# A change to a kernel

A Trainium2 kernel in raw Bass. Each change is traced through the code before it is run; then its result is given, and at the end why.

## The inputs

From the reference program:

~~~python
kernel_name = 'mk_adaln_ffn_d1_seqx_r2_a35757'
_drawn_inputs = setup_inputs
def setup_inputs(seed: int=0):
    np.random.seed(seed)
    _w = jnp.asarray
    def _rec_inputs():
        import jax
        import jax.numpy as jnp
        _rk = jax.random.key(seed)
        x = 0.5 + 0.2887 * jax.random.normal(jax.random.fold_in(_rk, 1), (8, 1024, 512), jnp.float32)
        _lenS = 1024 - jax.random.randint(jax.random.fold_in(_rk, 7), (8,), 0, max(1, 1024 // 4) + 1, jnp.int32)
        _lenS2 = 1024 - jax.random.randint(jax.random.fold_in(_rk, 8), (8,), 0, max(1, 1024 // 4) + 1, jnp.int32)
        condB_zX = jax.random.uniform(jax.random.fold_in(_rk, 11), (8,), jnp.float32, 0.0, 0.983423)
        condB_zY = jax.random.uniform(jax.random.fold_in(_rk, 12), (8,), jnp.float32, 0.0, 0.979075)
        condB_zR = jax.random.uniform(jax.random.fold_in(_rk, 13), (8,), jnp.float32, 0.0, 0.9968)
        return (x, condB_zX, condB_zY, condB_zR)
    x, condB_zX, condB_zY, condB_zR = _rec_inputs()
    def _L0_cond_setup():
        import jax, jax.numpy as jnp
        import numpy as np
        key = jax.random.key(seed)
        k1, k2, k3, k4 = jax.random.split(key, 4)
        B, H, W = (64, 512, 512)
        return {'y': jax.random.uniform(k1, (B, H, W), dtype=jnp.float32), 'zX': jax.random.uniform(k2, (B, 1), dtype=jnp.float32), 'zY': jax.random.uniform(k3, (B, 1), dtype=jnp.float32), 'zR': jax.random.uniform(k4, (B, 1), dtype=jnp.float32), 'dx': 1, 'dy': 1}
    _L0_cond_all = _L0_cond_setup()
    _L0_cond_in = {k: v for k, v in _L0_cond_all.items() if k in ()}
    del _L0_cond_all
    def _L0_ffn_setup():
        import jax, jax.numpy as jnp
        import numpy as np
        LORA_DIM = 16
        LORA_TOKEN_INDEX = 1
        B, S, D, H = (4, 1024, 512, 2048)
        key = jax.random.key(seed)
        ks = jax.random.split(key, 6)
        x = jax.random.normal(ks[0], (B, S, D), dtype=jnp.float32)
        W1 = jax.random.normal(ks[1], (H, D), dtype=jnp.float32) * 0.02
        b1 = jnp.zeros((H,), dtype=jnp.float32)
        W2 = jax.random.normal(ks[2], (D, H), dtype=jnp.float32) * 0.02
        b2 = jnp.zeros((D,), dtype=jnp.float32)
        scale = jnp.asarray(0.001, dtype=jnp.float32)
        return {'x': x, 'W1': W1, 'b1': b1, 'W2': W2, 'b2': b2, 'scale': scale}
    _L0_ffn_all = _L0_ffn_setup()
    _L0_ffn_in = {k: v for k, v in _L0_ffn_all.items() if k in ('W1', 'b1', 'W2', 'b2', 'scale')}
    del _L0_ffn_all
    return {'x': x, 'condB_zX': condB_zX, 'condB_zY': condB_zY, 'condB_zR': condB_zR, 'L0_ffn_W1': _L0_ffn_in['W1'], 'L0_ffn_b1': _L0_ffn_in['b1'], 'L0_ffn_W2': _L0_ffn_in['W2'], 'L0_ffn_b2': _L0_ffn_in['b2'], 'L0_ffn_scale': _L0_ffn_in['scale']}
def setup_inputs(seed=0):
    import zlib
    import numpy as np
    out = dict(_drawn_inputs(seed))
    spreads = {'L0_ffn_b1': (0.0, 0.1), 'L0_ffn_b2': (0.0, 0.1)}
    factors = {'condB_zR': 3.461}
    for name, (base, spread) in spreads.items():
        noise = np.random.default_rng([zlib.crc32(name.encode()), seed]).standard_normal(out[name].shape)
        drawn = base * np.exp(spread * noise) if base else spread * noise
        out[name] = jnp.asarray(drawn.astype(out[name].dtype))
    for name, factor in factors.items():
        out[name] = (out[name] * factor).astype(out[name].dtype)
    return out
~~~

## The kernel

This version passes the check below. Parts that the changes do not touch are left out, as marked.

~~~python
import concourse.bass as bass
from concourse import mybir
from contextlib import ExitStack
def adaln_ffn_kernel(nc: bass.Bass, xT, xs, x, xn, pk, w1, w2, b2, out):
    f32 = mybir.dt.float32
    f32r = mybir.dt.float32r
    ALU = mybir.AluOpType
    ACT = mybir.ActivationFunctionType
    B, S, D = 8, 1024, 512
    NK, NI = 16, 8
    EP = nc.dram_tensor("ep_scratch", (B * 8, D), f32, kind="Internal").ap()
    UV = nc.dram_tensor("uv_scratch", (NI, 2, 128, 512), f32, kind="Internal").ap()
    TD = nc.dram_tensor("td_scratch", (NI, 128, 512), f32, kind="Internal").ap()
    ctx = ExitStack()
    with ctx:
        def sb(name, shape, dt=f32):
            return ctx.enter_context(nc.sbuf_tensor(name, shape, dt))
        def sems(names):
# ... lines 19 to 25 stand in the diff
            SA = early.enter_context(nc.sbuf_tensor("SA", [128, 4, 16], f32))
            tb0 = early.enter_context(nc.sbuf_tensor("tb0", [128, 4, 16], f32))
            s0 = early.enter_context(nc.sbuf_tensor("s0", [128, 5, 2, 512], f32))
        W2l = sb("W2l", [128, NK, 512], f32r)
        W2h = sb("W2h", [128, NK, 512], f32r)
        yh0 = sb("yh0", [128, 5, 2, 512], f32r)
        yl0 = sb("yl0", [128, 5, 2, 512], f32r)
# ... lines 33 to 42 left out
        R1 = sb("R1", [128, 2, 4, 256])
        Ts = sb("Ts", [128, 4, 256])
        UVs = sb("UVs", [128, 4, 512])
        W2s = sb("W2s", [128, 2, 512])
        xr = sb("xr", [128, 4, 512])
        EB1 = sb("EB1", [128, 256])
        EB2 = sb("EB2", [128, 4, 128])
        PK = sb("PK", [128, 160])
        XS = sb("XS", [128, 6, 18])
# ... lines 52 to 54 left out
        zc = sb("zc", [128, 2, B + 1])
        po = [ctx.enter_context(nc.psum_tensor(f"po{t}", [128, 512], f32)) for t in range(4)]
        ph = [ctx.enter_context(nc.psum_tensor(f"ph{t}", [128, 512], f32)) for t in range(4)]
# ... lines 58 to 64 left out
        s_wz, s_on, s_sel, s_dg, s_zc, s_nw, s_na, s_nm, s_ep = sems("s_wz s_on s_sel s_dg s_zc s_nw s_na s_nm s_ep")
        s_row, s_de, s_sten, s_plain, s_fold1, s_nb = sems("s_row s_de s_sten s_plain s_fold1 s_nb")
        s_p1, s_p2, s_p6, s_p5, s_p3, s_p7, s_p4 = sems("s_p1 s_p2 s_p6 s_p5 s_p3 s_p7 s_p4")
        s_l2E, s_l2L = sems("s_l2E s_l2L")
        s_cpP, s_cpU, s_cpV, s_c11, s_c22, s_c21 = sems("s_cpP s_cpU s_cpV s_c11 s_c22 s_c21")
        s_actE, s_actL, s_ghE, s_ghL, s_glE, s_glL = sems("s_actE s_actL s_ghE s_ghL s_glE s_glL")
        s_outer, s_w1hB, s_w1hT, s_w1hQ = sems("s_outer s_w1hB s_w1hT s_w1hQ")
        s_w1lB, s_w1lT, s_w1lQ, s_top0, s_top1, s_top3 = sems("s_w1lB s_w1lT s_w1lQ s_top0 s_top1 s_top3")
# ... lines 73 to 84 stand in the diff
        d_U, d_V, d_o = sems("d_U0 d_U1"), sems("d_V0 d_V1"), sems("d_o0 d_o1 d_o2 d_o3")
        def pairs(b, i):
            return 8 * b + i + 1
# ... lines 88 to 98 stand in the diff
            return 22 * b + 11 * h + i + t + 1
        def tiles2(b, n):
            return 16 * b + n + 1
        def slot2(b, n):
# ... lines 103 to 114 left out
        def evs(b, h, t):
            return 8 * b + 4 * h + t + 1
        def half_of(b, i):
            return 16 * (4 * (b - 1) + i // 2 + 1)
# ... lines 119 to 129 stand in the diff
        def four(a):
            return a.rearrange("p (c s) -> p c s", c=4)
        def flat(a):
            return a.rearrange("p a q -> p (a q)")
        def ytile(n):
            return (y1, y2)[n // 4][:, :, 128 * (n % 4):128 * (n % 4) + 128]
        def x_at(b, n):
            x_ = Xs[8 if b else n]
            return [x_[:, r:r + 4, c:c + 128] for r, c in ((1, 1), (0, 1), (2, 1), (1, 0), (1, 2))]
        def sums_at(b, n):
            pair = SS if b else s0[:, n - 1 if n < 4 else n - 3, :, :]
            return four(pair[:, 0, :]), four(pair[:, 1, :])
        def x_done(b, n):
            return (d_x[8], 16 * (8 * b + n - 7)) if b else (d_x[n], 16)
# ... lines 144 to 149 stand in the diff
            return yl0[:, s, :, :] if s < 5 else yl1[:, s - 5, :, :]
        def pair_at(b, h, i):
            return (i + 6) % 8 if (b, h) == (0, 1) else i
        def tile_of(b, h, i, lt):
# ... lines 154 to 156 left out
        def raw_at(i):
            return UVs[:, 2 * (i % 2):2 * (i % 2) + 2, :] if i in (2, 3, 6, 7) else R1[:, i % 2, :, :]
# ... lines 159 to 163 left out
        def rows2_done(b, j):
            if b:
                return d_e2, 16 * (4 * b + j - 2)
            return ((s_rows2, 1), (d_f1, 16), (d_f2, 16), (d_e2, 16))[j]
        def bank_of(b, h, i, lt):
            if h == 0:
                return ph[i % 2 if lt else 2 + i % 2]
            return ph[i % 4 if lt else (i + 2) % 4]
        block = ctx.enter_context(nc.Block())
        @block.sync
        def _(e):
            def load_X(b, n):
                if (b, n) > (1, 0):
                    pb, pn = (b, n - 1) if n else (b - 1, 7)
                    e.wait_ge(s_mul, at_mul(pb, pn))
                    e.wait_ge(s_mt, at_sum(pb, pn))
                e.dma_start(X[:, :, :].rearrange("p r s -> p (r s)"), xT[b, n]).then_inc(d_x[8], 16)
            def load_x0(n):
                e.dma_start(Xs[n].rearrange("p r s -> p (r s)"), xT[0, n]).then_inc(d_x[n], 16)
            def load_EB1(b, i):
                if (b, i) == (0, 4):
                    e.wait_ge(d_ep, 16)
                else:
                    pb, pi = (b, i - 1) if i else (b - 1, 7)
                    e.wait_ge(s_outer, summed(pb, pi))
# ... lines 189 to 232 left out
            def keep_W1(i):
                e.wait_ge(d_r[i % 2], added(0, i))
                e.dma_start(UV[i].rearrange("h p q -> p h q"),
                            R1[:, i % 2, :, :].rearrange("p (h a) q -> p h (a q)", h=2)).then_inc(d_keep[i % 2], 16)
            def load_W1(i):
                q = pair_at(0, 1, i)
                e.wait_ge(d_keep[q % 2], 16 * (q // 2))
# ... lines 240 to 245 left out
                e.dma_start(dst, UV[q].rearrange("h p q -> p h q")).then_inc(d_back[i % 2], 16)
            def load_Q(b, i):
# ... lines 248 to 253 left out
                e.dma_start(R1[:, 1, 2 * s:2 * s + 2, :], TD[i].rearrange("p (a q) -> p a q", a=2)).then_inc(d_q[s], 16)
            def load_xr(b, h):
# ... lines 256 to 261 left out
                elif nb < B:
                    e.wait_ge(s_yl[2], nb)
# ... lines 264 to 269 left out
                if b:
                    e.wait_ge(s_scal, b)
                e.dma_start(XS[:, :, :].rearrange("p r s -> p (r s)"), xs[b]).then_inc(d_xs, 16)
# ... lines 273 to 280 stand in the diff
                load_x0(n)
            keep_W1(2)
            load_W2(0, 2)
# ... lines 284 to 421 left out
        def _(e):
            def diagonal(a, v):
                return e.affine_select(DG[:, a, :], v.broadcast_to([128, 128]), [[-1, 128]],
                                       ALU.is_equal, 0.0, base=0, channel_multiplier=1)
            def side(b, n):
                mid, up, down, left, right = x_at(b, n)
                st, sd = sums_at(b, n)
                e.wait_ge(*x_done(b, n))
                pb, pn = (b, n - 1) if n else (b - 1, 7)
                e.wait_ge(s_tile, at_tile(pb, pn))
                if (b, n) == (1, 0):
                    e.wait_ge(s_w2l, tiles2(0, 9))
                e.tensor_tensor(sd, up, down, ALU.add).then_inc(s_md, 1)
            def token(b, n):
                mid, up, down, left, right = x_at(b, n)
                st, sd = sums_at(b, n)
                e.tensor_tensor(st, left, right, ALU.add).then_inc(s_mt, 1)
# ... lines 439 to 444 stand in the diff
                if (b, i) > (1, 0):
                    pb, pi = (b, i - 1) if i else (b - 1, 7)
                    e.wait_ge(d_td, 16 * strassen(pb, pi))
                    e.wait_ge(s_w1lT, strassen(pb, pi))
                e.wait_ge(d_r[f], added(b, i))
                e.tensor_tensor(Ts[:, 0:4:2, :], R1[:, f, 0:1, :].broadcast_to([128, 2, 256]), R1[:, f, 1:3, :],
                                ALU.subtract).then_inc(s_top0, 1)
            def top1(b, i):
                e.wait_ge(s_top0, strassen(b, i))
                e.tensor_tensor(Ts[:, 1, :], Ts[:, 0, :], R1[:, i % 2, 2, :], ALU.subtract).then_inc(s_top1, 1)
            def top3(b, i):
                e.wait_ge(s_top1, strassen(b, i))
                e.tensor_tensor(Ts[:, 3, :], Ts[:, 1, :], R1[:, i % 2, 3, :], ALU.add).then_inc(s_top3, 1)
            def add_b2(b, h):
                e.wait_ge(d_xr, 16 * (2 * b + h + 1))
                e.dma_start(xr[:, :, :], bass.AP(b2.tensor, 0, [[0, 128], [0, 4], [1, D]]),
                            accum_op=ALU.add).then_inc(d_xa, 16)
            e.memset(wz[:, :], 0.0).then_inc(s_wz, 1)
            e.memset(ON[:, :], 1.0).then_inc(s_on, 1)
            e.wait_ge(s_on, 1)
            diagonal(2, ON[:, 0:1]).then_inc(s_sel, 1)
# ... lines 466 to 474 stand in the diff
                side(1, n)
                token(1, n)
            add_W1(1, 0)
# ... lines 478 to 512 left out
                    add_W1(b + 1, 1)
        @block.tensor
        def _(e):
# ... lines 516 to 542 stand in the diff
                    wc = slice(128 * c, 128 * c + 128)
                    e.matmul(bank[:, :], W1h[:, f, blk, wc], yh[:, q, c, :], start=first and c == 0, stop=False,
                             skip_group_check=not first)
                    e.matmul(bank[:, :], W1h[:, f, blk, wc], yl[:, q, c, :], start=False, stop=False,
                             skip_group_check=not first)
                    mm = e.matmul(bank[:, :], W1l[:, f, blk, wc], yh[:, q, c, :], start=False, stop=c == 1,
                                  skip_group_check=not first)
                return mm
            def term(bank, w, blk, part, s, first, last):
                for c in range(2):
                    mm = e.matmul(bank[:, :], w[:, 1, blk, 128 * c:128 * c + 128], part[:, s, c, :],
                                  start=first and c == 0, stop=last and c == 1)
                return mm
            def layer2(t, b, h, i, lt):
                k, st = tile_of(b, h, i, lt), slice(128 * t, 128 * t + 128)
                e.matmul(po[t][:, :], gh[:, lt, st], W2h[:, k, :], start=i == 0 and lt == 0, stop=False)
                e.matmul(po[t][:, :], gh[:, lt, st], W2l[:, k, :], start=False, stop=False)
                return e.matmul(po[t][:, :], gl[:, lt, st], W2h[:, k, :], start=False, stop=i == NI - 1 and lt == 1)
            def layer2_early(b, h, i, t):
# ... lines 562 to 568 left out
                mm = layer2(t, b, h, i, 0)
                if t == 3:
                    mm.then_inc(s_l2E, 1)
            def layer2_late(b, h, i):
# ... lines 573 to 575 left out
                for t in range(4):
                    mm = layer2(t, b, h, i, 1)
                    if i == NI - 1 or t == 3:
                        mm.then_inc(s_l2L, 1)
            e.wait_ge(s_wz, 1)
            for _ in range(20):
# ... lines 582 to 606 stand in the diff
                    term(bank, W1h, 2 * s + lt, yh0, s, s == 0, False)
            e.wait_ge(s_w1lB, 1)
# ... lines 609 to 616 stand in the diff
                mm.then_inc(done, 1)
            for src, w, ready in ((gh, W2h, s_w2h), (gl, W2h, s_glE), (gh, W2l, s_w2l)):
                e.wait_ge(ready, 1)
                if ready is s_w2h:
                    e.wait_ge(s_rows2, 1)
                for t in range(4):
                    mm = e.matmul(po[t][:, :], src[:, 0, 128 * t:128 * t + 128], w[:, 1, :], start=w is W2h and src is gh,
                                  stop=False)
            mm.then_inc(s_l2E, 1)
            layer2_late(0, 0, 0)
            for i in range(2, NI):
                f = i % 2
                e.wait_ge(s_w1lB, i)
                product(ph[2 + f], f, 1, 0, True)
                product(ph[2 + f], f, 3, 1, False).then_inc(s_plain, 1)
                for t in range(4):
                    layer2_early(0, 0, i - 1, t)
                product(ph[f], f, 0, 0, True)
                product(ph[f], f, 2, 1, False).then_inc(s_p3, 1)
                layer2_late(0, 0, i - 1)
            past = (0, 0, 7)
            for b in range(B):
                for i in range(NI if b else 0):
                    f = i % 2
# ... lines 641 to 650 stand in the diff
                        e.wait_ge(s_yl[3], b)
                    e.wait_ge(s_w1lT, strassen(b, i))
                    e.wait_ge(s_cpP, strassen(b, i))
# ... lines 654 to 657 left out
                    if i == 0:
                        e.wait_ge(s_yl[2], b)
# ... lines 660 to 662 left out
                    if i == 0:
                        e.wait_ge(s_yl[4], b)
                    e.wait_ge(s_cpV, strassen(b, i))
                    product(X_, f, 1, 4, False).then_inc(s_p3, 1)
                    past = (b, 0, i)
                if b == 0:
                    for i in range(NI):
# ... lines 670 to 672 left out
                        if i == 0:
                            e.wait_ge(s_yl[5], 1)
                        product(ph[(i + 2) % 4], f, 0, 5, True)
                        if i == 0:
                            e.wait_ge(s_yl[6], 1)
                        product(ph[(i + 2) % 4], f, 2, 6, False).then_inc(s_plain, 1)
                        for t in range(4):
                            layer2_early(*past, t)
                        product(ph[i % 4], f, 1, 5, True)
                        product(ph[i % 4], f, 3, 6, False).then_inc(s_p4, 1)
                        layer2_late(*past)
                        past = (0, 1, i)
                for i in range(NI if b else 0):
                    f, o = second(i)
                    e.wait_ge(s_w1lQ, quads(b, i))
                    if i == 0:
                        e.wait_ge(s_yl[5], b + 1)
                    product(ph[i % 4], f, o, 5, True).then_inc(s_p7, 1)
                    for t in range(4):
                        layer2_early(*past, t)
                    if i == 0:
                        e.wait_ge(s_yl[6], b + 1)
                    e.wait_ge(s_c22, strassen(b, i))
                    product(ph[i % 4], f, o + 1, 6, False).then_inc(s_p4, 1)
                    layer2_late(*past)
                    past = (b, 1, i)
            for t in range(4):
                layer2_early(*past, t)
# ... lines 701 to 710 stand in the diff
                    e.wait_ge(s_zc, 4)
                elif (b, n) == (2, 0):
                    e.wait_ge(s_S3, 1)
                    e.wait_ge(s_yl[4], 1)
                e.wait_ge(*x_done(b, n))
                e.activation(ytile(n), mid, ACT.Identity, bias=zc[:, 1, b:b + 1],
                             scale=zc[:, 0, b:b + 1]).then_inc(s_sq, 1)
            def part_h(b, s):
                src = parts_of[s]
                if s < 2:
                    e.wait_ge(s_tile, at_tile(b, 3))
                elif s == 2:
                    e.wait_ge(s_S1, b)
                elif s == 3:
                    e.wait_ge(s_S2, b)
                elif s == 4:
                    e.wait_ge(s_S4, b)
                elif s == 5 and b:
                    if b > 1:
                        e.wait_ge(s_p7, strassen(b - 1, 7))
                    else:
                        e.wait_ge(s_p4, 8)
                    e.wait_ge(s_S3, b)
# ... lines 734 to 745 stand in the diff
                        e.wait_ge(s_w1lB, i - 2)
                        e.wait_ge(d_keep[f], 16 * (i // 2 - 1))
                    elif b == 1 and i < 2:
# ... lines 749 to 764 stand in the diff
                    raw = R1[:, i % 2, :, :]
                    if i > 2:
                        e.wait_ge(s_p3, i - 1)
                e.activation(W1h[:, i % 2, 0:4, :], raw, ACT.Copy).then_inc(s_w1hB, 1)
            def w1hB(b, i):
                f = i % 2
                e.wait_ge(d_r[f], added(b, i))
                e.activation(W1h[:, f, 0:3, :], R1[:, f, 1:4, :], ACT.Copy).then_inc(s_w1hB, 1)
            def w1hT(b, i):
                e.wait_ge(s_top3, strassen(b, i))
                e.activation(W1h[:, i % 2, 3:5, :], Ts[:, 0:2, :], ACT.Copy).then_inc(s_w1hT, 1)
            def w1hQ(b, i):
                s = i % 2
                if b == 0:
                    e.wait_ge(s_p4, i - 1)
                    if i > 3:
                        e.wait_ge(d_back[s], 16 * (i // 2 - 1))
                    e.activation(W1h[:, s, 0:4, :], four_blocks(i), ACT.Copy).then_inc(s_w1hQ, 1)
                    return
                f, o = second(i)
                if i == 1:
                    e.wait_ge(s_p3, pairs(b, 7))
# ... lines 787 to 789 left out
                e.activation(W1h[:, f, o:o + 2, :], R1[:, 1, 2 * s:2 * s + 2, :], ACT.Copy).then_inc(s_w1hQ, 1)
            def w2h(b, n):
                e.wait_ge(s_w2f, tiles2(b, n))
                e.activation(W2h[:, n ^ 1, :], w2s_at(b, n), ACT.Copy).then_inc(s_w2h, 1)
            def cpP(b, i):
                e.wait_ge(s_p1, strassen(b, i))
                e.activation(UVs[:, 0, :], ph[i % 2][:, :], ACT.Copy).then_inc(s_cpP, 1)
            def cpU(b, i):
# ... lines 798 to 800 left out
                e.activation(UVs[:, 1, :], ph[i % 2][:, :], ACT.Copy).then_inc(s_cpU, 1)
# ... lines 802 to 806 left out
            def gelu_E(b, h, i):
                bank, k = bank_of(b, h, i, 0), tile_of(b, h, i, 0)
                if b == 0:
                    e.wait_ge(s_plain, 8 * h + i + 1)
# ... lines 811 to 814 left out
                e.activation(bank[:, :], bank[:, :], ACT.Gelu, bias=b1t[:, k:k + 1]).then_inc(s_actE, 1)
            def gelu_L(b, h, i):
                bank, k = bank_of(b, h, i, 1), tile_of(b, h, i, 1)
                if h == 0:
                    e.wait_ge(s_p3, pairs(b, i))
# ... lines 820 to 823 left out
                e.activation(bank[:, :], bank[:, :], ACT.Gelu, bias=b1t[:, k:k + 1]).then_inc(s_actL, 1)
            def ghE(b, h, i):
# ... lines 826 to 829 left out
                e.activation(gh[:, 0, :], bank_of(b, h, i, 0)[:, :], ACT.Copy).then_inc(s_ghE, 1)
            def ghL(b, h, i):
# ... lines 832 to 835 left out
                e.activation(gh[:, 1, :], bank_of(b, h, i, 1)[:, :], ACT.Copy).then_inc(s_ghL, 1)
            def load_x0(n):
                e.dma_start(Xs[n].rearrange("p r s -> p (r s)"), xT[0, n]).then_inc(d_x[n], 16)
            def diagonals(j):
                e.wait_ge(s_sel, 1)
                e.wait_ge(s_sc, 6)
                for c in range(4):
                    v = SA[:, c, 2 * j:2 * j + 1] if j < 2 else SA[:, 0, 8 + 2 * c:9 + 2 * c]
                    e.activation(DE[:, j, c, :], DG[:, 2, :], ACT.Copy, scale=v).then_inc(s_de, 1)
            load_x0(0)
            load_x0(2)
            e.dma_start(xr[:, 0:2, :].rearrange("p a q -> p (a q)"), xn).then_inc(d_N, 16)
# ... lines 848 to 868 stand in the diff
            gelu_L(0, 0, 0)
            ghL(0, 0, 0)
            w1h_plain(2)
            scaled(0, 4)
            w2h(0, 0)
            w2h(0, 1)
            gelu_E(0, 0, 1)
            gelu_L(0, 0, 1)
            ghE(0, 0, 1)
            w2h(0, 2)
            outer(0, 4)
            for i in range(1, 7):
                w2h(0, 2 * i + 1)
                ghL(0, 0, i)
                if 1 < i < 5:
                    outer(0, i + 3)
                gelu_E(0, 0, i + 1)
                if i < 6:
                    w1h_plain(i + 2)
                ghE(0, 0, i + 1)
                w2h(0, 2 * i + 2)
                if i < 4:
                    scaled(0, 4 + i)
                elif i == 5:
                    part_h(0, 5)
                    part_h(0, 6)
                    scaled(1, 0)
                elif i == 6:
                    scaled(1, 1)
                gelu_L(0, 0, i + 1)
            w2h(0, 15)
            scaled(1, 2)
# ... lines 901 to 903 left out
            scaled(1, 3)
            gelu_L(0, 1, 0)
            for i in range(1, 7):
# ... lines 907 to 910 left out
                if i == 4:
                    outer(1, 0)
                if i < 5:
                    scaled(1, 3 + i)
                if i == 2:
                    part_h(1, 0)
                elif i == 3:
                    part_h(1, 1)
# ... lines 919 to 939 left out
            for b in range(1, B):
# ... lines 941 to 1035 left out
                if b + 1 < B:
                    w2h(b + 1, 3)
                    part_h(b + 1, 5)
                gelu_E(b, 1, 7)
                ghE(b, 1, 7)
                if b + 1 < B:
                    outer(b + 1, 2)
# ... lines 1043 to 1045 left out
        def _(e):
            def scalars(b):
                cen, o, tb = XS[:, 1:5, 2:17:2], SC[:, b % 2, :, :], scr[:, :, :]
                up, down, left, right = XS[:, 0:4, 2:17:2], XS[:, 2:6, 2:17:2], XS[:, 1:5, 1:16:2], XS[:, 1:5, 3:18:2]
                if b == 0:
                    cen, o, tb = XS0[:, 1:5, 1:17], SA[:, :, :], tb0[:, :, :]
                    up, down, left, right = XS0[:, 0:4, 1:17], XS0[:, 2:6, 1:17], XS0[:, 1:5, 0:16], XS0[:, 1:5, 2:18]
                else:
                    e.wait_ge(d_xs, 16 * b)
                e.tensor_scalar(o, cen, zc[:, 0, b:b + 1], zc[:, 1, b:b + 1], ALU.mult, ALU.add).then_inc(s_sc, 1)
                e.tensor_tensor(tb, up, down, ALU.add).then_inc(s_sc, 1)
                e.wait_ge(s_sc, 6 * b + 1)
                e.tensor_tensor(o, o, cen, ALU.mult).then_inc(s_sc, 1)
                e.wait_ge(s_sc, 6 * b + 3)
                e.scalar_tensor_tensor(o, tb, zt[:, b, 0:1], o, ALU.mult, ALU.add).then_inc(s_sc, 1)
                e.wait_ge(s_sc, 6 * b + 4)
                e.tensor_tensor(tb, left, right, ALU.add).then_inc(s_sc, 1)
                e.wait_ge(s_sc, 6 * b + 5)
# ... lines 1064 to 1104 stand in the diff
                e.tensor_tensor(nB, nM[:, 0:256], nM[:, 256:512], ALU.add).then_inc(s_nb, 1)
                e.wait_ge(s_nw, 1)
                e.tensor_tensor(nW, nW, nM[:, 128:384], ALU.mult).then_inc(s_nm, 1)
                e.wait_ge(s_na, 1)
                e.wait_ge(s_nm, 1)
                e.scalar_tensor_tensor(nW, nA, zt[:, 8, 1:2], nW, ALU.mult, ALU.add).then_inc(s_nm, 1)
                e.wait_ge(s_nb, 1)
                e.wait_ge(s_nm, 2)
                e.scalar_tensor_tensor(even, nB, zt[:, 8, 0:1], nW, ALU.mult, ALU.add).then_inc(s_ep, 1)
            def w1l_plain(i):
                raw = UVs[:, 2:4, :].rearrange("p h (a q) -> p (h a) q", a=2) if i == 1 else R1[:, i % 2, :, :]
                e.wait_ge(s_w1hB, i)
                e.tensor_tensor(W1l[:, i % 2, 0:4, :], raw, W1h[:, i % 2, 0:4, :].bitcast(f32),
                                ALU.subtract).then_inc(s_w1lB, 1)
            def mul(b, n):
                e.wait_ge(s_sq, at_tile(b, n))
                e.tensor_tensor(ytile(n), ytile(n), x_at(b, n)[0], ALU.mult).then_inc(s_mul, 1)
            def fin(b, n):
                e.wait_ge(s_mul, at_mul(b, n))
                e.wait_ge(s_md, at_sum(b, n))
                e.scalar_tensor_tensor(ytile(n), sums_at(b, n)[1], zt[:, b, 0:1], ytile(n),
                                       ALU.mult, ALU.add).then_inc(s_fin, 1)
            def tile(b, n):
                e.wait_ge(s_fin, at_fin(b, n))
                e.wait_ge(s_mt, at_sum(b, n))
                e.scalar_tensor_tensor(ytile(n), sums_at(b, n)[0], zt[:, b, 1:2], ytile(n),
                                       ALU.mult, ALU.add).then_inc(s_tile, 1)
            def part_l(b, s):
                src = parts_of[s]
                e.wait_ge(s_yh[s], parts(b, s))
                e.tensor_tensor(yl_at(s), src, yh_at(s).bitcast(f32), ALU.subtract).then_inc(s_yl[s], 1)
            def sum1(b):
                e.wait_ge(s_tile, 8 * b + 8)
                for t in range(2):
                    e.wait_ge(d_o[t], 16 * (2 * b - 1))
                e.tensor_tensor(S1, A21, A22, ALU.add).then_inc(s_S1, 1)
            def sum2(b):
                e.wait_ge(s_S1, b)
                e.tensor_tensor(A11, A11, S1, ALU.subtract).then_inc(s_S2, 1)
# ... lines 1144 to 1175 left out
            def w1lQ(b, i):
                e.wait_ge(s_w1hQ, quads(b, i))
                s, w = i % 2, 2
                if b == 0:
                    e.tensor_tensor(W1l[:, s, 0:4, :], four_blocks(i), W1h[:, s, 0:4, :].bitcast(f32),
                                    ALU.subtract).then_inc(s_w1lQ, 1)
                    return
                f, o = second(i)
                e.tensor_tensor(W1l[:, f, o:o + w, :], R1[:, 1, 2 * s:2 * s + w, :], W1h[:, f, o:o + w, :].bitcast(f32),
                                ALU.subtract).then_inc(s_w1lQ, 1)
            def c11(b, i):
                e.wait_ge(s_cpP, strassen(b, i))
                e.wait_ge(s_p2, strassen(b, i))
                Y_ = ph[2 + i % 2]
                e.tensor_tensor(Y_[:, :], Y_[:, :], UVs[:, 0, :], ALU.add).then_inc(s_c11, 1)
            def c22(b, i):
                e.wait_ge(d_V[i % 2], half_of(b, i))
                e.wait_ge(s_p7, strassen(b, i))
                e.tensor_tensor(ph[(i + 2) % 4][:, :], ph[i % 4][:, :], UVs[:, 3 * (i % 2), :], ALU.add).then_inc(s_c22, 1)
            def c21(b, i):
                e.wait_ge(d_U[i % 2], half_of(b, i))
                e.wait_ge(s_p4, pairs(b, i))
                Z_ = ph[i % 4]
                e.tensor_tensor(Z_[:, :], Z_[:, :], UVs[:, 1 + i % 2, :], ALU.add).then_inc(s_c21, 1)
            def glE(b, h, i):
                e.wait_ge(s_ghE, steps(b, h, i))
                e.tensor_tensor(gl[:, 0, :], bank_of(b, h, i, 0)[:, :], gh[:, 0, :].bitcast(f32),
                                ALU.subtract).then_inc(s_glE, 1)
            def glL(b, h, i):
                e.wait_ge(s_ghL, steps(b, h, i))
                e.tensor_tensor(gl[:, 1, :], bank_of(b, h, i, 1)[:, :], gh[:, 1, :].bitcast(f32),
                                ALU.subtract).then_inc(s_glL, 1)
            def ev(b, h, t):
# ... lines 1209 to 1211 left out
                e.tensor_tensor(xr[:, t, :], po[t][:, :], xr[:, t, :], ALU.add).then_inc(s_ev, 1)
            e.wait_ge(d_pk, 16)
            e.tensor_scalar(zc[:, 0, :], zt[:, :, 2], -1.0, None, ALU.mult).then_inc(s_zc, 1)
            e.tensor_tensor(zc[:, 1, :], zt[:, :, 0], zt[:, :, 1], ALU.add).then_inc(s_zc, 1)
            e.wait_ge(s_zc, 2)
            e.tensor_scalar(zc[:, 1, :], zc[:, 1, :], -2.0, None, ALU.mult).then_inc(s_zc, 1)
            e.wait_ge(s_zc, 3)
# ... lines 1219 to 1242 stand in the diff
            fold(0, 1, 0, 4)
            w2l(0, 0)
            w2l(0, 1)
# ... lines 1246 to 1248 left out
            mul(0, 4)
# ... lines 1250 to 1252 left out
            for i in range(1, 7):
                w2l(0, 2 * i + 1)
                glL(0, 0, i)
                if i < 5:
                    if i > 1:
                        mul(0, 3 + i)
                    sums0(3 + i)
                    fin(0, 3 + i)
# ... lines 1261 to 1267 left out
                if i == 5:
                    part_l(0, 5)
                    mul(1, 0)
                    fin(1, 0)
                elif i == 6:
                    part_l(0, 6)
                    scalars(1)
                    tile(1, 0)
                    mul(1, 1)
# ... lines 1277 to 1456 left out
def kernel(x, condB_zX, condB_zY, condB_zR, L0_ffn_W1, L0_ffn_b1, L0_ffn_W2, L0_ffn_b2, L0_ffn_scale):
# ... lines 1458 to 1462 left out
    w1 = _np.asarray(L0_ffn_W1).reshape(4, 128, 4, 128, 4).transpose(0, 2, 3, 4, 1).reshape(8, 2, 128, 2, 2, 128)
    w1 = w1.transpose(0, 2, 3, 1, 4, 5).reshape(8, 128, 1024)
# ... lines 1465 to 1493 left out
~~~

## The check

Each version is built for the chip and then run in the instruction-level simulator with its race detector on. The run must end, and the outputs must be finite and agree with the reference within bounds. A version can fail by a data race, a semaphore race, a deadlock, NaN or inf, wrong values, a read of memory that it has not written, or a refusal by the build. The simulator fills memory that was never written with NaN and refuses most reads of bytes that still belong to an earlier tile.

## Change 1, to the kernel above

~~~diff
--- before.py
+++ after.py
@@ -19,7 +19,7 @@
             return [ctx.enter_context(nc.semaphore(n)) for n in names.split()]
         with ExitStack() as early:
             x0 = early.enter_context(nc.sbuf_tensor("x0", [128, 8, 1024], f32))
-            DG = early.enter_context(nc.sbuf_tensor("DG", [128, 4, 128], f32))
+            DG = early.enter_context(nc.sbuf_tensor("DG", [128, 3, 128], f32))
             wz = early.enter_context(nc.sbuf_tensor("wz", [128, 256], mybir.dt.bfloat16))
             ON = early.enter_context(nc.sbuf_tensor("ON", [128, 128], f32))
             DE = early.enter_context(nc.sbuf_tensor("DE", [128, 3, 4, 128], f32))
@@ -73,12 +73,12 @@
         s_w2f, s_w2h, s_w2l, s_ev, s_scal, s_sc = sems("s_w2f s_w2h s_w2l s_ev s_scal s_sc")
         s_sq, s_md, s_mt, s_mul, s_fin, s_tile = sems("s_sq s_md s_mt s_mul s_fin s_tile")
         s_S1, s_S2, s_S3, s_S4 = sems("s_S1 s_S2 s_S3 s_S4")
-        s_sd, s_st = sems("s_sd1 s_sd2"), sems("s_st1 s_st2")
+        s_sd1, s_st1, s_yht, s_ylt = sems("s_sd1 s_st1 s_yht s_ylt")
         s_yh = sems(" ".join(f"s_yh{s}" for s in range(7)))
         s_yl = sems(" ".join(f"s_yl{s}" for s in range(7)))
         d_pk, d_N, d_ep, d_xs = sems("d_pk d_N d_ep d_xs")
-        d_raw, d_keep, d_back = sems("d_raw0 d_raw1"), sems("d_keep0 d_keep1"), sems("d_back0 d_back1")
-        s_rows2, d_f1, d_f2 = sems("s_rows2 d_f1 d_f2")
+        d_keep, d_back = sems("d_keep0 d_keep1"), sems("d_back0 d_back1")
+        s_rows2, d_f1, d_f2, d_raw0, d_raw1 = sems("s_rows2 d_f1 d_f2 d_raw0 d_raw1")
         d_e1, d_e2, d_td, d_us, d_vs, d_xr, d_xa = sems("d_e1 d_e2 d_td d_us d_vs d_xr d_xa")
         d_x = sems(" ".join(f"d_x{n}" for n in range(9)))
         d_r, d_q, d_w = sems("d_r0 d_r1"), sems("d_q0 d_q1"), sems("d_w0 d_w1 d_w2 d_w3")
@@ -88,11 +88,11 @@
         def strassen(b, i):
             return 8 * (b - 1) + i + 1
         def summed(b, i):
-            return 8 * b + i - 1
+            return 8 * b + i
         def quads(b, i):
             return 8 * b + i - 1
         def parts(b, s):
-            return b + 1 if s in (0, 1, 5, 6) else b
+            return b + 1 if s > 4 else b
         def steps(b, h, i):
             return 16 * b + 8 * h + i + 1
         def late(b, h, i, t=0):
@@ -119,11 +119,11 @@
         def added(b, i):
             return 16 * (4 * b + i // 2)
         def at_sum(b, n):
-            return 8 * b + n - 2
+            return 8 * b + n - 1
         def at_mul(b, n):
-            return 8 * b + n
+            return 8 * b + n + 1
         def at_fin(b, n):
-            return 8 * b + n - 2
+            return 8 * b + n - 1
         def at_tile(b, n):
             return 8 * b + n + 1
         Xs = [x0[:, n, 0:780].rearrange("p (r s) -> p r s", r=6) for n in range(8)] + [X[:, :, :]]
@@ -144,6 +144,8 @@
         A11, A12, A21, A22 = y1[:, 0:2, :], y1[:, 2:4, :], y2[:, 0:2, :], y2[:, 2:4, :]
         S1 = xr[:, 0:2, :]
         parts_of = (A11, A12, S1, A11, A12, A21, A22)
+        def first4(y_, n):
+            return y_[:, 0:2, :, 128 * n:128 * n + 128].rearrange("p s c q -> p (s c) q")
         def yh_at(s):
             return yh0[:, s, :, :] if s < 5 else yh1[:, s - 5, :, :]
         def yl_at(s):
@@ -273,8 +275,7 @@
             e.dma_start(PK[:, :], pk).then_inc(d_pk, 16)
             load_x0(1)
             load_x0(3)
-            for i in range(2):
-                e.dma_start(UVs[:, 2 * i:2 * i + 2, :].rearrange("p h q -> p (h q)"), w1[i]).then_inc(d_raw[i], 16)
+            e.dma_start(flat(UVs[:, 0:2, :]), w1[0]).then_inc(d_raw0, 16)
             load_W2(0, 0)
             load_W2(0, 1)
             for n in (5, 6, 7):
@@ -439,6 +440,9 @@
             def add_W1(b, i):
                 f = i % 2
                 e.wait_ge(s_outer, summed(b, i))
+                if (b, i) == (0, 1):
+                    e.dma_start(flat(UVs[:, 2:4, :]), w1[1], accum_op=ALU.add).then_inc(d_raw1, 16)
+                    return
                 e.dma_start(flat(R1[:, f, :, :]), w1[i], accum_op=ALU.add).then_inc(d_r[f], 16)
             def top0(b, i):
                 f = i % 2
@@ -466,9 +470,7 @@
             e.wait_ge(d_pk, 16)
             diagonal(1, zt[:, 0, 1:2]).then_inc(s_dg, 1)
             diagonal(0, zt[:, 0, 0:1]).then_inc(s_dg, 1)
-            e.wait_ge(s_zc, 4)
-            diagonal(3, zc[:, 1, 0:1]).then_inc(s_dg, 1)
-            for i in range(2, NI):
+            for i in range(1, NI):
                 add_W1(0, i)
             add_b2(0, 0)
             for n in range(7):
@@ -516,27 +518,38 @@
             def raw0():
                 mid, up, down, left, right = x_at(0, 0)
                 e.wait_ge(d_x[0], 16)
-                for d, k, src in ((1, 1, left), (1, 1, right), (0, 2, up), (0, 2, down), (3, 3, mid)):
-                    e.wait_ge(s_dg, k)
-                    mm = e.matmul(four(po[0][:, :]), DG[:, d, :], src, start=src is left, stop=src is mid)
+                for d, src in ((1, left), (1, right), (0, up), (0, down)):
+                    e.wait_ge(s_dg, 2 - d)
+                    mm = e.matmul(four(po[0][:, :]), DG[:, d, :], src, start=src is left, stop=src is down)
                 return mm
-            def tokens0(n):
-                e.wait_ge(s_st[n - 1], 1)
-                e.matmul(four(po[n][:, :]), DG[:, 1, :], sums_at(0, n)[0], start=True, stop=False)
-            def channels0(n):
-                e.wait_ge(s_sd[n - 1], 1)
-                return e.matmul(four(po[n][:, :]), DG[:, 0, :], sums_at(0, n)[1], start=False, stop=True)
+            def sums1():
+                st, sd = sums_at(0, 1)
+                e.wait_ge(s_st1, 1)
+                e.matmul(four(po[1][:, :]), DG[:, 1, :], st, start=True, stop=False)
+                e.wait_ge(s_sd1, 1)
+                return e.matmul(four(po[1][:, :]), DG[:, 0, :], sd, start=False, stop=True)
             def even_row(j):
                 for c in range(4):
                     e.wait_ge(s_de, 4 * j + c + 1)
                     mm = e.matmul((ph[1], ph[3], po[3])[j][:, 128 * c:128 * c + 128], ON[:, :], DE[:, j, c, :], start=True, stop=True)
                 mm.then_inc(s_row, 1)
-            def full(bank, blk, part, s, first):
+            def full(bank, blk, part, n, first):
                 raw = UVs[:, 0:2, :].rearrange("p h (a q) -> p (h a) q", a=2)
+                cols = slice(128 * n, 128 * n + 128)
                 for c in range(2):
-                    mm = e.matmul(bank[:, 256 * s:256 * s + 256], raw[:, blk, 128 * c:128 * c + 128],
-                                  part[:, c, 256 * s:256 * s + 256], start=first and c == 0, stop=not first and c == 1)
+                    mm = e.matmul(bank[:, cols], raw[:, blk, 128 * c:128 * c + 128], part[:, c, cols],
+                                  start=first and c == 0, stop=not first and c == 1)
                 return mm
+            def pair0(n):
+                e.wait_ge(s_tile, n + 1)
+                full(ph[2], 1, A11, n, True)
+                mm = full(ph[2], 3, A12, n, False)
+                if n == 3:
+                    mm.then_inc(s_plain, 1)
+                full(ph[0], 0, A11, n, True)
+                mm = full(ph[0], 2, A12, n, False)
+                if n == 3:
+                    mm.then_inc(s_p3, 1)
             def product(bank, f, blk, s, first):
                 yh, yl, q = (yh0, yl0, s) if s < 5 else (yh1, yl1, s - 5)
                 for c in range(2):
@@ -582,25 +595,15 @@
                 e.matmul(ph[0][:, 0:256], wz[:, 0:128], wz[:, :], start=True, stop=True)
             raw0().then_inc(s_sten, 1)
             even_row(0)
-            for n in (1, 2):
-                tokens0(n)
-                channels0(n).then_inc(s_sten, 1)
+            sums1().then_inc(s_sten, 1)
             even_row(1)
+            e.wait_ge(s_fold1, 1)
+            pair0(0)
             even_row(2)
-            e.wait_ge(s_fold1, 1)
-            e.wait_ge(s_tile, 2)
-            full(ph[2], 1, A11, 0, True)
-            full(ph[2], 3, A12, 0, False)
-            full(ph[0], 0, A11, 0, True)
-            full(ph[0], 2, A12, 0, False)
-            e.wait_ge(s_tile, 4)
-            full(ph[2], 1, A11, 1, True)
-            full(ph[2], 3, A12, 1, False).then_inc(s_plain, 1)
-            full(ph[0], 0, A11, 1, True)
-            full(ph[0], 2, A12, 1, False).then_inc(s_p3, 1)
-            e.wait_ge(s_outer, 2)
-            e.wait_ge(s_yh[0], 1)
-            e.wait_ge(s_yh[1], 1)
+            for n in range(1, 4):
+                pair0(n)
+            e.wait_ge(s_outer, 3)
+            e.wait_ge(s_yht, 4)
             e.wait_ge(s_w1hB, 1)
             for bank, lt in ((ph[3], 1), (ph[1], 0)):
                 for s in range(2):
@@ -609,8 +612,7 @@
             for bank, lt in ((ph[3], 1), (ph[1], 0)):
                 for s in range(2):
                     term(bank, W1l, 2 * s + lt, yh0, s, False, False)
-            e.wait_ge(s_yl[0], 1)
-            e.wait_ge(s_yl[1], 1)
+            e.wait_ge(s_ylt, 4)
             for bank, lt, done in ((ph[3], 1, s_plain), (ph[1], 0, s_p3)):
                 for s in range(2):
                     mm = term(bank, W1h, 2 * s + lt, yl0, s, False, s == 1)
@@ -641,10 +643,10 @@
                     X_, Y_ = ph[f], ph[2 + f]
                     e.wait_ge(s_w1lB, 8 * b + i)
                     if i == 0:
-                        e.wait_ge(s_yl[0], b + 1)
+                        e.wait_ge(s_yl[0], b)
                     product(X_, f, 0, 0, True).then_inc(s_p1, 1)
                     if i == 0:
-                        e.wait_ge(s_yl[1], b + 1)
+                        e.wait_ge(s_yl[1], b)
                     product(Y_, f, 2, 1, True).then_inc(s_p2, 1)
                     layer2_early(*past, 0)
                     if i == 0:
@@ -701,10 +703,6 @@
             layer2_late(*past)
         @block.scalar
         def _(e):
-            def square(n):
-                mid = x_at(0, n)[0]
-                e.wait_ge(*x_done(0, n))
-                e.activation(ytile(n), mid, ACT.Square).then_inc(s_sq, 1)
             def scaled(b, n):
                 mid = x_at(b, n)[0]
                 if (b, n) == (0, 1):
@@ -734,12 +732,17 @@
                 elif b == 0:
                     e.wait_ge(s_tile, 8)
                 e.activation(yh_at(s), src, ACT.Copy).then_inc(s_yh[s], 1)
+            def part0_h(n):
+                e.wait_ge(s_tile, n + 1)
+                e.activation(first4(yh0, n), ytile(n), ACT.Copy).then_inc(s_yht, 1)
             def outer(b, i):
                 f, j = i % 2, i // 2
-                row = EB1[:, :]
+                row, to = EB1[:, :], R1[:, f, :, :]
                 if b == 0 and i < 4:
-                    row = ph[3][:, 256 * f:256 * f + 256]
-                    e.wait_ge(s_row, 2)
+                    row = ph[1 if i == 1 else 3][:, 256 * f:256 * f + 256]
+                    if i == 1:
+                        to = UVs[:, 2:4, :].rearrange("p h (a q) -> p (h a) q", a=2)
+                    e.wait_ge(s_row, 1 if i == 1 else 2)
                     e.wait_ge(s_scal, 1)
                 else:
                     if b == 0:
@@ -749,16 +752,16 @@
                         e.wait_ge(s_w1lQ, quads(0, 4 + i))
                     elif i == 1:
                         e.wait_ge(s_w1lQ, quads(b - 1, 7))
-                    e.wait_ge(d_e1, 16 * (summed(b, i) - 2))
+                    e.wait_ge(d_e1, 16 * (summed(b, i) - 3))
                 for cd in range(4):
                     h, c = divmod(cd, 2)
-                    m = e.activation(R1[:, f, 2 * h:2 * h + 2, 128 * c:128 * c + 128],
+                    m = e.activation(to[:, 2 * h:2 * h + 2, 128 * c:128 * c + 128],
                                      row.rearrange("p (a q) -> p a q", a=2),
                                      ACT.Copy, scale=SC[:, b % 2, cd, j:j + 1])
                 m.then_inc(s_outer, 1)
             def w1h_plain(i):
                 if i == 1:
-                    e.wait_ge(s_fold1, 2)
+                    e.wait_ge(d_raw1, 16)
                     raw = UVs[:, 2:4, :].rearrange("p h (a q) -> p (h a) q", a=2)
                 else:
                     e.wait_ge(d_r[i % 2], added(0, i))
@@ -848,21 +851,25 @@
             load_x0(4)
             e.wait_ge(d_pk, 16)
             e.activation(junk[:, :], zt[:, 0, 0:1], ACT.Gelu)
-            square(0)
+            e.wait_ge(s_zc, 4)
+            scaled(0, 0)
             scaled(0, 1)
             diagonals(0)
             scaled(0, 2)
+            diagonals(1)
             scaled(0, 3)
-            diagonals(1)
+            outer(0, 1)
             diagonals(2)
+            part0_h(0)
             e.wait_ge(d_N, 16)
             e.activation(nW, nM[:, 128:384], ACT.Identity, bias=zc[:, 1, 8:9], scale=zc[:, 0, 8:9]).then_inc(s_nw, 1)
             outer(0, 2)
+            part0_h(1)
             e.wait_ge(s_row, 3)
             e.activation(EB2[:, :, :].rearrange("p a q -> p (a q)"), po[3][:, :], ACT.Copy).then_inc(s_rows2, 1)
+            part0_h(2)
             outer(0, 3)
-            part_h(0, 0)
-            part_h(0, 1)
+            part0_h(3)
             w1h_plain(1)
             gelu_E(0, 0, 0)
             ghE(0, 0, 0)
@@ -1064,41 +1071,35 @@
                 e.scalar_tensor_tensor(o, tb, zt[:, b, 1:2], o, ALU.mult, ALU.add).then_inc(s_sc, 1)
                 e.wait_ge(s_sc, 6 * b + 6)
                 e.tensor_scalar(SC[:, b % 2, :, :], o if b else SA[:, :, 1:16:2], zt[:, b, 3:4], None, ALU.mult).then_inc(s_scal, 1)
-            def tokens0(n):
-                mid, up, down, left, right = x_at(0, n)
-                e.wait_ge(d_x[n], 16)
-                e.tensor_tensor(sums_at(0, n)[0], left, right, ALU.add).then_inc(s_st[n - 1], 1)
-            def channels0(n):
-                mid, up, down, left, right = x_at(0, n)
-                e.wait_ge(d_x[n], 16)
-                e.tensor_tensor(sums_at(0, n)[1], up, down, ALU.add).then_inc(s_sd[n - 1], 1)
+            def sums1():
+                mid, up, down, left, right = x_at(0, 1)
+                st, sd = sums_at(0, 1)
+                e.wait_ge(d_x[1], 16)
+                e.tensor_tensor(st, left, right, ALU.add).then_inc(s_st1, 1)
+                e.tensor_tensor(sd, up, down, ALU.add).then_inc(s_sd1, 1)
             def sums0(n):
                 mid, up, down, left, right = x_at(0, n)
                 st, sd = sums_at(0, n)
                 e.wait_ge(d_x[n], 16)
-                if n == 4:
-                    e.wait_ge(s_sten, 3)
                 e.tensor_tensor(sd, up, down, ALU.add).then_inc(s_md, 1)
                 e.tensor_tensor(st, left, right, ALU.add).then_inc(s_mt, 1)
             def tile0(n):
                 e.wait_ge(s_sten, n + 1)
-                if n == 0:
-                    e.wait_ge(s_sq, 1)
-                    e.scalar_tensor_tensor(ytile(n), ytile(n), zc[:, 0, 0:1], four(po[n][:, :]),
-                                           ALU.mult, ALU.add).then_inc(s_tile, 1)
-                else:
-                    e.wait_ge(s_mul, at_mul(0, n))
-                    e.tensor_tensor(ytile(n), ytile(n), four(po[n][:, :]), ALU.add).then_inc(s_tile, 1)
-            def fold_W1(i):
-                raw = UVs[:, 2 * i:2 * i + 2, :].rearrange("p h (a q) -> p (h a) q", a=2)
-                e.wait_ge(d_raw[i], 16)
+                e.wait_ge(s_mul, at_mul(0, n))
+                e.tensor_tensor(ytile(n), ytile(n), four(po[n][:, :]), ALU.add).then_inc(s_tile, 1)
+            def fold0():
+                raw = UVs[:, 0:2, :].rearrange("p h (a q) -> p (h a) q", a=2)
+                e.wait_ge(d_raw0, 16)
                 e.wait_ge(s_row, 1)
                 for cd in range(4):
                     h, c = divmod(cd, 2)
                     blk = raw[:, 2 * h:2 * h + 2, 128 * c:128 * c + 128]
-                    m = e.scalar_tensor_tensor(blk, ph[1][:, 256 * i:256 * i + 256].rearrange("p (a q) -> p a q", a=2),
+                    m = e.scalar_tensor_tensor(blk, ph[1][:, 0:256].rearrange("p (a q) -> p a q", a=2),
                                                SC[:, 0, cd, 0:1], blk, ALU.mult, ALU.add)
                 m.then_inc(s_fold1, 1)
+            def part0_l(n):
+                e.wait_ge(s_yht, n + 1)
+                e.tensor_tensor(first4(yl0, n), ytile(n), first4(yh0, n).bitcast(f32), ALU.subtract).then_inc(s_ylt, 1)
             def natural():
                 e.wait_ge(d_N, 16)
                 e.tensor_tensor(nA, nA, nC, ALU.add).then_inc(s_na, 1)
@@ -1219,24 +1220,25 @@
             e.tensor_tensor(zc[:, 1, :], zc[:, 1, :], zt[:, :, 2], ALU.add).then_inc(s_zc, 1)
             e.wait_ge(s_zc, 4)
             scalars(0)
-            tokens0(1)
-            channels0(1)
-            tokens0(2)
-            channels0(2)
+            sums1()
+            mul(0, 0)
+            sums0(2)
             tile0(0)
             mul(0, 1)
+            fold0()
+            tile0(1)
+            mul(0, 2)
+            fin(0, 2)
+            tile(0, 2)
             sums0(3)
-            tile0(1)
-            fold_W1(0)
-            mul(0, 2)
-            tile0(2)
             mul(0, 3)
             fin(0, 3)
             tile(0, 3)
-            fold_W1(1)
-            part_l(0, 0)
-            part_l(0, 1)
+            part0_l(0)
+            part0_l(1)
             w1l_plain(1)
+            part0_l(2)
+            part0_l(3)
             glE(0, 0, 0)
             fold(0, 0, 0, 4)
             glL(0, 0, 0)
~~~

### Trace

1. Hunks in order.
- `DG` shrinks to [128, 3, 128].
- Semaphores: `s_sd1 s_st1 s_yht s_ylt`, `d_raw0 d_raw1` replace lists.
- `summed` = 8b+i; `parts` = b+1 only for s > 4.
- `at_sum`, `at_fin` = 8b+n-1; `at_mul` = 8b+n+1.
- New view `first4`.
- Sync: only `w1[0]` is loaded, into `UVs[:, 0:2]`.
- GpSimd `add_W1(0, 1)` accumulates `w1[1]` into `UVs[:, 2:4]`; `diagonal(3)` and its `s_zc` wait go.
- TensorE: `raw0` loses `mid`; `sums1`; `full` takes 128 columns; `pair0` on `ph[2]`, `ph[0]`; new waits `s_outer` 3, `s_yht` 4, `s_ylt` 4; `s_yl[0..1]` wait for b.
- ScalarE: `square` goes; `part0_h`; `outer(0, 1)` reads `ph[1]`, writes `UVs[:, 2:4]`; new order.
- VectorE: `sums1`, `sums0` without the `s_sten` 3 wait, `tile0`, `fold0`, `part0_l`; new order.

2. Counters. `s_outer`: increments come from outer(0,1), (0,2), (0,3), so `summed(0,1)`=1, `summed(0,7)`=7, `summed(1,0)`=8. `d_e1`: outer(0,4) is the first `EB1` user, 16*(4-3)=16, the old 16*(3-2). `s_mul`: mul(0,0) gives 1 = `at_mul(0,0)`; mul(1,0) is the ninth, 9. `s_md`/`s_mt`: sums0(2) is first, `at_sum(0,2)`=1; sums0(7) gives 6; side(1,0) gives 7 = `at_sum(1,0)`. `at_fin(0,2)`=1 likewise. `s_sq`: scaled(0,0) gives 1 = `at_tile(0,0)`, after `s_zc` 4. `parts(1,0)`=1, since part_h(1,0) is now the first increment of `s_yh[0]`; TensorE waits `s_yl[0]` ≥ 1 at b=1. All agree.

3. `DG`. Indices used: 0, 1, 2, inside 3. `raw0` waits `s_dg` 2-1=1 for d=1 and 2 for d=0, matching the order diagonal(1), diagonal(0). The dropped term returns as mid*(zc0*mid+zc1) through scaled and mul, the same sum as zc0*mid² + zc1*mid.

4. Removed wait `s_sten` 3 in sums0(4). `sums_at(0,4)` is slot 4-3=1, the slot of n=2. Slot 1 is now read by VectorE's fin(0,2) and tile(0,2), not TensorE. tile(0,3) waits on `s_fin`, and part0_l(2) waits `s_yht` 3, which follows `s_tile` 3. That completion precedes sums0(4). Slot 0 (read by TensorE `sums1`) is next written only for n=3 → slot 2, never slot 0 again (n=4..7 use 1..4). Closed.

5. `first4`. `yh0[:, 0:2, :, 128n:128n+128]` is [128, 2, 2, 128]; s step 1024, c step 512, so (s c) merges to 4 rows, the shape of `ytile(n)`. Rows 0:2 are A11, rows 2:4 A12. Four tiles cover 512 columns. TensorE reads after `s_yht` 4 and `s_ylt` 4. Do `yh0`/`yl0` overlap freed early tensors? Per partition: x0 32768, DG 1536, wz 512, ON 512, DE 6144, SA 256, tb0 256, s0 20480, total 62464 bytes, under the 65536 of W2l plus W2h. `yh0` lies beyond. Within W2h, s0 starts at 41984-32768=9216, in tile k=4; tile k=1 (2048..4096) covers wz, ON and DE rows 0..511 bytes... precisely bytes 34816..36864: ON's tail end at 35328, then DE. w2h(0,0) waits `s_w2f`, produced in lines left out; ScalarE has by then passed gelu waits that follow all `even_row` matmuls.

6. `UVs[:, 2:4]`. Writer outer(0,1) covers h=0..1, c=0..1, all 4×256 columns. `add_W1(0,1)` waits `s_outer` 1; `w1h_plain(1)` waits `d_raw1` 16; `w1l_plain(1)` waits `s_w1hB` 1. Accumulating DMA is issued from GpSimd, as the Trainium skill page "DMA: Bandwidth & Descriptors" requires. `s_scal` 1 covers `SC`.

7. PSUM flags in `pair0`. Each n opens `ph[2]` columns 128n..128n+128 with start, which clears the bank's bits. The group of n finishes before n+1 starts, so earlier columns keep their data. TensorE matmuls complete in order, so the n=3 increments cover all. gelu reads after `s_plain` 1 and `s_p3` 1. pair0(n) waits `s_tile` n+1, exactly the tile holding those columns.

8. `po[3]` and `ph[3]`. even_row(2) writes `po[3]`; ScalarE reads after `s_row` 3. outer(0,2), (0,3) read `ph[3]` after `s_row` 2; `term` overwrites after `s_outer` 3, which also covers outer(0,1)'s read of `ph[1]`. fold0's read of `ph[1]` is covered by `s_fold1` 1.

9. `ph[1]` has two readers on two engines. VectorE `fold0` reads `ph[1][:, 0:256]` after `d_raw0` 16 and `s_row` 1. ScalarE outer(0,1) reads `ph[1][:, 256:512]` after `s_row` 1 and `s_scal` 1. Does any chain order them?
- Before fold0's read, VectorE waits: mul(0,1) on `s_sq` 2, so scaled(0,1), and fold0 on `s_row` 1, so through even_row(0) diagonals(0). Nothing from outer(0,1).
- Before outer(0,1), ScalarE runs scaled(0,2), diagonals(1), scaled(0,3): waits `d_x[2]`, `s_sel`, `s_sc` 6, `d_x[3]`. From VectorE this gives only `scalars(0)`. The printed waits of `scaled` for batch 0 are `s_zc` and `x_done`; none follows fold0.
- `s_row` 1 comes from even_row(0), issued before TensorE's `s_fold1` wait.
No semaphore orders the two in either direction. Both cover all 128 partitions of one bank. The Trainium skill page "PSUM — Partial Sum Buffer" states that ScalarE and VectorE on the same bank and quadrant collide even read against read and on disjoint columns. In the old code only VectorE read `ph[1]` here, so this pairing is new. This is a PSUM bank conflict.

10. Other bank pairs. tile0(0), tile0(1) read `po[0]`, `po[1]` after `s_sten` 1, 2; TensorE rewrites `po` after `s_yht` 4, later than `s_tile` 2. No ScalarE access there early.

11. Deadlock check. TensorE: even_row(1) needs `s_de` 8 (diagonals(1), waits only early values); `s_fold1` needs mul(0,1), tile0(0), `s_row` 1, all earlier; pair0(0) needs `s_tile` 1; even_row(2) needs diagonals(2), after outer(0,1). ScalarE part0_h(1..3) need `s_tile` 2..4; VectorE reaches tile(0,3) needing only `s_sq` 4, given before outer(0,1). part0_l(0..1) need `s_yht` 2; w1l_plain(1) needs `w1h_plain(1)`, after part0_h(3) and `d_raw1`; `s_row` 3 needs no later VectorE work. No cycle.

12. Semaphore ambiguity. `s_plain` 1 and `s_p3` 1 come from TensorE in order; `s_tile` increments come from VectorE alone in order 0,1,2,3; `d_raw0`, `d_raw1` carry one DMA each. `s_md` passes from VectorE to GpSimd at side(1,0), which waits `s_tile` 8.

13. Weighing. Counts, shapes, values and waits close. The one open fault is step 9: unordered ScalarE and VectorE reads of bank `ph[1]`, early in batch 0, missing an ordering edge on every schedule. The doubt is whether a read-with-read pair is reported when the two do not overlap in simulated time. The forecast is a data race in the form of a PSUM bank conflict.

Verdict before the run: it fails with a data race (chance of passing: 30 in 100).

### Result

The version failed with a data race.

~~~text
PsumBankConflict: PSUM bank conflict (core 0): Activation READ(ph1) and the earlier DVE READ(ph1) both use PSUM bank 5, partitions 0-31, and nothing orders them: the earlier instruction is DVE instruction #22 and engine Activation is only synchronized with DVE instructions through #11.
Prior Instruction I-12201 : DVE TensorScalarPtr out=[dt.float32@UVs_set+640:[[2048, 128], [256, 2], [1, 128]]] in=[dt.float32@ph1_set:[[512, 128], [1, 256]], dt.float32@SC_set+24:[[64, 128], [1, 1]], dt.float32@UVs_set+640:[[2048, 128], [256, 2], [1, 128]]] op0=AluOpType.mult reverse0=False op1=AluOpType.add reverse1=False apply_transpose=False is_tensor_scalar_addr=False is_scalar_tensor_tensor=True is_tensor_tensor_scan=False negate_second_output=False  update:S[s_fold1]++1
Current Instruction I-9318 : ACT Activation wait:S[s_scal]>=1 out=[dt.float32@UVs_set+1024:[[2048, 128], [256, 2], [1, 128]]] in=[dt.float32@ph1_set+256:[[512, 128], [1, 256]], 0, dt.float32@SC_set:[[64, 128], [1, 1]], 0] func=ActivationFunctionType.Copy 
~~~

## Trying a fix

Step 9 found it: DVE #22, I-12201, is fold0's last `ph1` read; Activation I-9318 is outer(0, 1)'s first, at `ph1_set+256`, synchronized only through DVE #11. ScalarE must wait `s_fold1` 1 before that read; a VectorE wait on `s_outer` would delay `pair0` behind ScalarE.

~~~diff
--- before.py
+++ after.py
@@ -743,4 +743,5 @@
                     if i == 1:
                         to = UVs[:, 2:4, :].rearrange("p h (a q) -> p (h a) q", a=2)
+                        e.wait_ge(s_fold1, 1)
                     e.wait_ge(s_row, 1 if i == 1 else 2)
                     e.wait_ge(s_scal, 1)
~~~

`s_fold1` rises on fold0's fourth and last instruction, so every read of `ph[1]` in `outer(0, 1)` follows those in `fold0`. The new risk is a deadlock, but fold0 needs only scaled(0, 0), scaled(0, 1), diagonals(0) and inputs, all issued before outer(0, 1). No counter changes. The remaining doubt is a second fault behind this one, perhaps in left-out lines; a pass is likely. Chance of passing: 83 in 100.

The patched version passed the check.

The pass confirms that `e.wait_ge(s_fold1, 1)` in `outer` orders the two reads, and it does not show the patched version on a chip. This cures the fault. The forecast's "fold0 needs only" is false: `tile0(0)` before it waits for `s_sten` 1, and thus through `raw0` for `s_dg` 2; no cycle follows. The patch gives up overlap between `fold0` and `outer(0, 1)`; a separate bank such as `po[2]` for the second read could keep it.

## Why change 1 failed

The rule comes from the Trainium skill page "PSUM — Partial Sum Buffer": two engines on one bank and quadrant collide, read against read and on disjoint columns too. Before the change only VectorE's `fold_W1` read these rows of `ph[1]`, so the rule, which is for two engines, did not apply between the reads. On a chip, overlap in time would raise `PSUM_COLLISION` and mostly give wrong reads, by the same page.

The trace in hindsight. The forecast was right. Step 9 decided it, with the right pair and rule. The check reports an unordered read-with-read pair of two engines in one bank and quadrant. Step 5 is right in "under the 65536 of W2l plus W2h": each is 16 × 512 × 4 = 32768 bytes, so the sum holds, but its "tile k=1 (2048..4096) covers wz, ON and DE rows 0..511 bytes" is wrong; bytes 34816 to 36864 hold all of ON and the first 1536 bytes of DE, not wz. That step also assumed how freed space is reused and rested on the left-out producer of `s_w2f`. Step 11 is too short in "needing only `s_sq` 4": before tile(0,3) VectorE also waits for `s_sten` 1 and 2, `d_raw0` 16, `s_row` 1 and the `d_x` loads, none of which closes a cycle. The patched version adds `s_fold1` 1 to what `outer(0, 1)` waits for, and its run ended without a deadlock.

To carry over. When a change moves an access to a PSUM tile to another engine, list every engine that touches the same quadrants of that bank in the same window and find a semaphore chain between each pair. Reads and disjoint columns need the order too, unless the two accesses lie in different banks or in different quadrants.
